# A change to a kernel

A Trainium2 kernel in raw Bass. Each change is traced through the code before it is run; then its result is given, and at the end why.

## The inputs

The reference program's inputs, by name, type and shape:

~~~text
x: float32 [8, 512, 256]
fside_16xSxS_0: float32 [16, 512, 512]
cond_64: float32 [8, 64]
mask_BxS_bk0: bool [8, 512]
L0_cond_g_in: float32 [256]
L0_cond_null_attn_bias: float32 [16]
L0_cond_Wq: float32 [256, 1024]
L0_cond_Wkv: float32 [256, 128]
L0_cond_Wo: float32 [1024, 256]
L0_cond_g_out: float32 [256]
L0_ffn_weight: float32 [256, 256]
L0_ffn_gate_w: float32 [8, 256]
L0_ffn_lora_U: float32 [8, 16, 256]
L0_ffn_lora_V: float32 [8, 256, 16]
~~~

## The kernel

This version passes the check below. Parts that the changes do not touch are left out, as marked.

~~~python
from contextlib import ExitStack
import concourse.bass as bass
from concourse import mybir
ALU = mybir.AluOpType
ACT = mybir.ActivationFunctionType
AX = mybir.AxisListType
F32 = mybir.dt.float32
BF16 = mybir.dt.bfloat16
U8 = mybir.dt.uint8
I32 = mybir.dt.int32
P = 128
B, N, D = 8, 512, 256
H, DH = 16, 64
INNER = H * DH
DC = D // P
MC = INNER // P
QT = N // P
E, R = 8, 16
EPS = 1e-5
SCALE = DH ** -0.5
FAR = 1e30
FW = D + E * R + E
PART = 4
class Layout:
    def __init__(self, late):
        self.late = late
        self.rounds = 1 if late else B
        self.preps = 2 if late else 1
        self.tiles = PART * self.preps
        self.nk = [P if late else P * (t + 1) for t in range(self.tiles)]
        self.k0 = [P * (t % PART) if late else 0 for t in range(self.tiles)]
        self.units = []
        for t in range(self.tiles):
            per = {P: 4, 2 * P: 2}.get(self.nk[t], 1)
            self.units += [(t, h, per) for h in range(0, H, per)]
        self.nu = len(self.units)
        self.first_side = 1 if late else 0
        self.sides = self.tiles + self.first_side
        self.batches = [[-1], [0, 1, 2, 3], [4, 5], [6, 7]] if late else [[0, 1, 2, 3]]
        self.last_unit = {(t, h // 8): u for u, (t, h, _) in enumerate(self.units)}
        self.side = {}
        u1 = {-1: -7, **{t: self.last_unit[t, 1] for t in range(self.tiles)}}
        for t in range(self.tiles):
            for hf in range(2):
                self.put(self.last_unit[t, hf], HALF_STAGES, t, hf)
        for t in range(-self.first_side, self.tiles):
            self.put(u1[t], TILE_STAGES, t, 0)
        self.pairs = []
        for k, batch in enumerate(self.batches):
            self.put(u1[batch[-1]], BATCH_STAGES, batch[-1], k)
            for m in range(0, len(batch), 2):
                self.put(u1[batch[-1]] + 2 * m, PAIR_STAGES, batch[-1], len(self.pairs))
                self.pairs.append((k, batch[m:m + 2]))
        self.steps = max(self.side) + 1
        self.order = [(n, x) for n in range(self.steps) for x in self.side.get(n, ())]
        self.x_uses = [x for _, x in self.order if x[0] in ("turn", "xtt", "tgt")]
        self.f_uses = [x for _, x in self.order if x[0] in ("ffn", "lora")]
    def put(self, start, stages, t, k):
        for lag, name in stages:
            pieces = self.side.setdefault(start + lag, [])
            pieces.append((name, t, k))
            pieces.sort(key=lambda x: (x[1], STAGE_ORDER.index(x[0]), x[2]))
    def at(self, n):
        return self.side.get(n, ())
HALF_STAGES = ((0, "delta"), (1, "p0"), (2, "den"), (4, "ctx"), (6, "turn"))
TILE_STAGES = ((7, "out"), (8, "out_end"), (9, "stat"), (10, "norm"), (11, "xtt"), (12, "ffn"), (13, "base"))
BATCH_STAGES = ((14, "gmax"), (15, "gexp"), (16, "gate"), (17, "tgt"))
PAIR_STAGES = ((18, "lora"), (19, "fin"))
STAGE_ORDER = [name for stages in (HALF_STAGES, TILE_STAGES, BATCH_STAGES, PAIR_STAGES) for _, name in stages]
def attention_ffn(nc, x_d, bias_d, cond_d, mask_d, g_in_d, nb_d, wq_d, wkv_d, wo_d, g_out_d,
                  w_d, gate_d, u_d, v_d, out_d):
    ctx = ExitStack()
    with ctx:
        def sb(name, shape, dt=F32):
            return ctx.enter_context(nc.sbuf_tensor(name, shape, dt))
        def bank(name):
            return ctx.enter_context(nc.psum_tensor(name, [P, 512], F32))
        def sem(name):
            return ctx.enter_context(nc.semaphore(name))
        x_all = sb("x_all", [P, B, QT, D])
        ident = sb("ident", [P, P])
        wq = sb("wq", [P, DC, INNER])
        wkk = sb("wkk", [P, DC, P])
        wvn = sb("wvn", [P, DC, DH + H])
        wo = sb("wo", [P, MC, D])
        wcat = sb("wcat", [P, DC, FW])
        vcat = sb("vcat", [P, D])
# ... lines 88 to 92 left out
        null_ctx = sb("null_ctx", [P, P])
        null_bias = sb("null_bias", [P, H])
# ... lines 95 to 100 left out
        xn_t = sb("xn_t", [P, DC, N])
# ... lines 102 to 110 left out
        attn_t = sb("attn_t", [P, MC, P])
# ... lines 112 to 134 left out
        o = [0]
        def carve(n):
            o[0] += n
            return big[:, o[0] - n:o[0]]
        bias_late = carve(H * P).rearrange("p (h k) -> p h k", h=H)
        q_late = carve(MC * N).rearrange("p (m n) -> p m n", m=MC)
        kt_late = carve(2 * N).rearrange("p (e n) -> p e n", e=2)
        xn_late = carve(PART * D).rearrange("p (j d) -> p j d", j=PART)
        lora_in_late = carve(PART * (FW - D)).rearrange("p (j n) -> p j n", j=PART)
        w_raw = carve(2 * D).rearrange("p (o d) -> p o d", o=2)
        u_raw = carve(D)
        gate_raw = carve(D)
        v_raw = carve(2 * E * R).rearrange("p (o n) -> p o n", o=2)
        wkv_raw = carve(DC * P).rearrange("p (c n) -> p c n", c=DC)
# ... lines 149 to 152 left out
        t_bank = bank("t_bank")
        c_bank = [bank("c_bank0"), bank("c_bank1")]
        x_bank = bank("x_bank")
        o_bank = bank("o_bank")
        f_bank = bank("f_bank")
        q_banks = s_bank + [t_bank, x_bank]
        xn_banks = [o_bank, f_bank]
        NAMES = """x_late_in0 x_late_in1 x_rest_in wq_in wkv_in small_in mask_in mask_late_in bias_masked_ready mask_zero g_in_in null_k_in bias_in bias_in0 bias_in1 bias_in2 bias_in3 wo_in ffn_in
            ident_zero ident_ready consts_ready wq_scaled wkk_ready wqk_ready null_q_ready bias_neg
            bias_ready mask_ready ffn_ps0 ffn_ps1 wcat_ready vcat_ps vcat_ready null_ctx_ready
            stats_done mv_done var_done rstd_done xn_done xnt_ps xnt_dve xnt_act k_ps kt_done v_ps v_done
            q_ps q_act q_dve s_ps scores_done exp_done t_ps probs_t_done pv_done
            delta_done p0_done den_done rden_done p0n_done null_part_done attn_mul_done attn_done
            x_ps x_read o_ps ostat_done omv_done ovar_done orstd_done xt_done
            f_ps f_read lora_in_done gmax_done gsub_done gexp_done gsum_done grec_done gate_done tg_done rest_done
            stored rest_stored wait_taken flag_max flag_ready""".split()
        s = {n: sem(n) for n in NAMES}
        def at(r, per, n):
            return r * per + n
        def held(eng, r):
            if not isinstance(r, int):
                eng.sem_inc(s["wait_taken"], 1)
        def q_of(p):
            return q_late if p else q_all
        def xn_of(L, t):
            return xn_late[:, t - PART, :] if t >= PART else xn[:, t, :]
        def lora_in_of(L, t0, n):
            if t0 >= PART:
                return lora_in_late[:, t0 - PART:t0 - PART + n, :]
            return lora_in[:, max(t0, 0):max(t0, 0) + n, :]
        def x_use(L, piece):
            return L.x_uses.index(piece)
        def f_use(L, piece):
            return L.f_uses.index(piece)
        def kt_of(p):
            return kt_late if p else kt_all
        block = ctx.enter_context(nc.Block())
        def sp_setup(eng):
            eng.dma_start(mask_row.rearrange("a b n -> a (b n)"),
                          mask_d.rearrange("(a b) n -> a (b n)", a=1)).then_inc(s["mask_in"], 16)
            for k in range(2):
                eng.dma_start(x_all[:, PART * k:PART * (k + 1), QT - 1, :],
                              x_d[PART * k:PART * (k + 1), (QT - 1) * P:, :].rearrange("b p d -> p b d")).then_inc(s[f"x_late_in{k}"], 16)
                if k == 0:
                    eng.dma_start(wkv_raw, wkv_d.rearrange("(c p) n -> p c n", c=DC)).then_inc(s["wkv_in"], 16)
                    eng.dma_start(wq[:, :, :], wq_d.rearrange("(c p) n -> p c n", c=DC)).then_inc(s["wq_in"], 16)
            eng.dma_start(bias_late, bias_d[:, (QT - 1) * P:, (QT - 1) * P:]
                          .rearrange("h p k -> p h k")).then_inc(s["bias_in"], 16)
            eng.dma_start(w_raw, w_d.rearrange("(o p) d -> p o d", p=P)).then_inc(s["ffn_in"], 16)
            eng.dma_start(u_raw, u_d.rearrange("e r d -> (e r) d")).then_inc(s["ffn_in"], 16)
            eng.dma_start(gate_raw[0:E, :], gate_d).then_inc(s["ffn_in"], 16)
            for c in range(2):
                eng.dma_start(v_raw[:, c, :].rearrange("p (e r) -> p e r", e=E),
                              v_d[:, c * P:(c + 1) * P, :].rearrange("e p r -> p e r")).then_inc(s["ffn_in"], 16)
            eng.dma_start(wo[:, :, :], wo_d.rearrange("(m p) n -> p m n", m=MC)).then_inc(s["wo_in"], 16)
            for b in range(B):
                eng.dma_start(x_all[:, b, 0:QT - 1, :],
                              x_d[b, 0:(QT - 1) * P, :].rearrange("(t p) d -> p t d", p=P)).then_inc(s["x_rest_in"], 16)
        def act_setup_dma(eng):
            with nc.allow_non_contiguous_dma("gains and the null value, one word a partition"):
                eng.dma_start(g_in[:, :], g_in_d.rearrange("(c p) -> p c", c=DC)).then_inc(s["g_in_in"], 16)
                eng.dma_start(null_k[:, :], cond_d[0:1, :].to_broadcast((P, DH))).then_inc(s["null_k_in"], 16)
                eng.dma_start(mask_late_raw, mask_d[:, (QT - 1) * P:].unsqueeze(0).to_broadcast((P, B, P))).then_inc(s["mask_late_in"], 16)
                eng.dma_start(null_bias[:, :], nb_d.rearrange("(a h) -> a h", a=1).to_broadcast((P, H))).then_inc(s["small_in"], 16)
                eng.dma_start(null_v[:, :], cond_d[1:2, :].to_broadcast((P, DH))).then_inc(s["small_in"], 16)
                for e in range(2):
                    eng.dma_start(null_vt[e * DH:(e + 1) * DH, :], cond_d[1:2, :].rearrange("a p -> p a")).then_inc(s["small_in"], 16)
                eng.dma_start(g_out[:, :], g_out_d.rearrange("(c p) -> p c", c=DC)).then_inc(s["small_in"], 16)
        SMALL = 5 * 16
        def pool_setup(eng):
            g = nc.gpsimd
            g.memset(ident[:, :], 0.0).then_inc(s["ident_zero"], 1)
            eng.wait_ge(s["ident_zero"], 1)
            g.affine_select(out=ident[:, :], in_=ident[:, :], compare_op=ALU.not_equal, fill=1.0, base=0,
                            pattern=[[-1, P]], channel_multiplier=1).then_inc(s["ident_ready"], 1)
            g.memset(pick[:, :], 0.0)
            g.memset(half[:, :], -0.5)
            g.memset(kt_all[:, :, :], 0.0)
            g.memset(kt_late, 0.0).then_inc(s["consts_ready"], 1)
            eng.wait_ge(s["consts_ready"], 1)
            g.memset(pick[0:1, :], 1.0).then_inc(s["consts_ready"], 1)
        def pool_null_key(eng):
            g = nc.gpsimd
            eng.wait_ge(s["null_k_in"], 16)
            for c in range(DC):
                eng.wait_ge(s["wq_scaled"], c + 1)
                g.tensor_tensor(wqk[:, c, :, :], wq[:, c, :].rearrange("p (h e) -> p h e", h=H),
                                null_k[:, None, :].to_broadcast((P, H, DH)), ALU.mult).then_inc(s["wqk_ready"], 1)
            eng.wait_ge(s["bias_neg"], 1)
            g.affine_select(out=bias_late, in_=bias_late, compare_op=ALU.is_ge, fill=FAR, base=0,
                            pattern=[[0, H], [-1, P]], channel_multiplier=1).then_inc(s["bias_ready"], 1)
        def pool_general_bias(eng):
            for j in range(QT):
                eng.wait_ge(s["bias_neg"], 2 + j)
                own = bias_all[j][:, :, j * P:(j + 1) * P]
                nc.gpsimd.affine_select(out=own, in_=own, compare_op=ALU.is_ge, fill=FAR, base=0,
                                        pattern=[[0, H], [-1, P]], channel_multiplier=1).then_inc(s["bias_ready"], 1)
        def pool_rstd(eng, L, r, p):
            ts = slice(PART * p, PART * (p + 1))
            eng.wait_ge(s["var_done"], at(r, L.preps, p + 1))
            nc.gpsimd.tensor_tensor(rstd[:, ts], mv[:, ts, 1], half[:, ts], ALU.pow).then_inc(s["rstd_done"], 1)
        def pool_mask(eng, u):
            t, h0, per = LATE.units[u]
            if u >= 8:
                eng.wait_ge(s["scores_done"], u - 7)
            nc.gpsimd.tensor_tensor(bias_masked[:, t % 2, h0:h0 + per, :], bias_late[:, h0:h0 + per, :],
                                    mask_late[:, t:t + 1, :].to_broadcast((P, per, P)), ALU.add).then_inc(s["bias_masked_ready"], 1)
        def pool_late_start(eng):
            pool_rstd(eng, LATE, 0, 0)
            pool_rstd(eng, LATE, 0, 1)
            pool_null_key(eng)
            eng.wait_ge(s["bias_ready"], 1)
            eng.wait_ge(s["mask_ready"], 1)
            for u in range(4):
                pool_mask(eng, u)
# ... lines 268 to 291 left out
        def dve_flag(eng):
            v = nc.vector
            words = mask_row.rearrange("a b n -> a (b n)").bitcast(I32).rearrange("a (b n) -> a b n", b=B)
            eng.wait_ge(s["mask_in"], 16)
            v.tensor_reduce(flag_f[0:1, :], words[:, :, 0:(QT - 1) * P // 4], axis=AX.XY, op=ALU.max).then_inc(s["flag_max"], 1)
            eng.wait_ge(s["flag_max"], 1)
            v.tensor_scalar(flag[0:1, :], flag_f[0:1, :], 1.0, None, ALU.min).then_inc(s["flag_ready"], 1)
        def dve_wkv(eng):
            v = nc.vector
            eng.wait_ge(s["g_in_in"], 16)
            eng.wait_ge(s["wkv_in"], 16)
            for c in range(DC):
                v.tensor_scalar(wkk[:, c, 0:DH], wkv_raw[:, c, 0:DH], g_in[:, c:c + 1], None, ALU.mult)
                v.tensor_scalar(wkk[:, c, DH:P], wkv_raw[:, c, 0:DH], g_in[:, c:c + 1], None, ALU.mult)
                last = v.tensor_scalar(wvn[:, c, 0:DH], wkv_raw[:, c, DH:P], g_in[:, c:c + 1], None, ALU.mult)
            last.then_inc(s["wkk_ready"], 1)
        def dve_wq(eng):
            eng.wait_ge(s["wq_in"], 16)
            for c in range(DC):
                nc.vector.tensor_scalar(wq[:, c, :], wq[:, c, :], g_in[:, c:c + 1], -SCALE, ALU.mult, ALU.mult).then_inc(s["wq_scaled"], 1)
        def dve_bias(eng):
            eng.wait_ge(s["bias_in"], 16)
            nc.vector.tensor_scalar(bias_late, bias_late, -1.0, None, ALU.mult).then_inc(s["bias_neg"], 1)
        def dve_mask_late(eng):
            eng.wait_ge(s["mask_late_in"], 16)
            nc.vector.tensor_scalar(mask_late, mask_late_raw, -FAR, FAR, ALU.mult, ALU.add).then_inc(s["mask_ready"], 1)
        def dve_null_q(eng):
            for c in range(DC):
                eng.wait_ge(s["wqk_ready"], c + 1)
                nc.vector.tensor_reduce(wvn[:, c, DH:DH + H], wqk[:, c, :, :], axis=AX.X, op=ALU.add).then_inc(s["null_q_ready"], 1)
        def dve_ffn(eng):
            v = nc.vector
            eng.wait_ge(s["small_in"], SMALL)
            v.tensor_copy(null_ctx[:, :], null_vt[:, 0:1].to_broadcast((P, P))).then_inc(s["null_ctx_ready"], 1)
            for c, bk in enumerate((o_bank, f_bank)):
                eng.wait_ge(s[f"ffn_ps{c}"], 1)
                v.tensor_scalar(wcat[:, c, :], bk[:, 0:FW], g_out[:, c:c + 1], None, ALU.mult).then_inc(s["wcat_ready"], 1)
            eng.wait_ge(s["vcat_ps"], 1)
            v.tensor_scalar(vcat[:, :], o_bank[:, 0:D], 1.0 / R, None, ALU.mult).then_inc(s["vcat_ready"], 1)
        def dve_general_setup(eng):
            v = nc.vector
            dve_wkv(eng)
            dve_wq(eng)
            dve_bias(eng)
            dve_null_q(eng)
            v.memset(mask_room[:, :], 0.0).then_inc(s["mask_zero"], 1)
            eng.wait_ge(s["mask_zero"], 1)
            v.tensor_scalar(mask_far[0:1, :, :], mask_row[:, :, :], -FAR, FAR, ALU.mult, ALU.add).then_inc(s["mask_ready"], 1)
            for k in range(2):
                eng.wait_ge(s[f"x_late_in{k}"], 16)
            eng.wait_ge(s["x_rest_in"], 16 * B)
        def dve_general_bias(eng):
            for j in range(QT):
                eng.wait_ge(s[f"bias_in{j}"], 16)
                nc.vector.tensor_scalar(bias_all[j], bias_all[j], -1.0, None, ALU.mult).then_inc(s["bias_neg"], 1)
        def dve_stats(eng, L, r, p):
            v = nc.vector
            ts = range(PART * p, PART * (p + 1))
            if L.late:
                eng.wait_ge(s[f"x_late_in{p}"], 16)
            for t in ts:
                xin = x_all[:, t, QT - 1, :] if L.late else x_all[:, r, t, :]
                v.bn_stats(stat[:, t, :], xin).then_inc(s["stats_done"], 1)
            for t in ts:
                eng.wait_ge(s["stats_done"], at(r, L.tiles, t + 1))
                held(eng, r)
                v.bn_aggr(mv[:, t, :], stat[:, t, :]).then_inc(s["mv_done"], 1)
            eng.wait_ge(s["mv_done"], at(r, L.tiles, ts[-1] + 1))
            v.tensor_scalar(mv[:, ts[0]:ts[-1] + 1, 1], mv[:, ts[0]:ts[-1] + 1, 1], EPS, None, ALU.add).then_inc(s["var_done"], 1)
        def dve_norm(eng, L, r, p):
            v = nc.vector
            eng.wait_ge(s["rstd_done"], at(r, L.preps, p + 1))
            for t in range(PART * p, PART * (p + 1)):
                xin = x_all[:, t, QT - 1, :] if L.late else x_all[:, r, t, :]
                v.tensor_scalar(xn_of(L, t), xin, mv[:, t, 0:1], rstd[:, t:t + 1], ALU.subtract, ALU.mult).then_inc(s["xn_done"], 1)
        def dve_project(eng, L, r, p, between=()):
            v = nc.vector
            eng.wait_ge(s["xnt_ps"], at(r, 2 * L.preps, 2 * p + 1))
            v.tensor_copy(xn_t[:, 0, :], xn_banks[0][:, :]).then_inc(s["xnt_dve"], 1)
            for m in range(1, MC, 2):
                eng.wait_ge(s["q_ps"], at(r, MC * L.preps, MC * p + m + 1))
                v.tensor_copy(q_of(p)[:, m, :], q_banks[m % 4][:, :]).then_inc(s["q_dve"], 1)
                if m // 2 < len(between):
                    between[m // 2](eng)
            eng.wait_ge(s["v_ps"], at(r, L.preps, p + 1))
            both = c_bank[1][:, 0:PART * (DH + H)].rearrange("p (j n) -> p j n", j=PART)
            v.tensor_copy(v_all[:, p, :, :], both[:, :, 0:DH])
            v.tensor_tensor(ns_all[:, p, :, :], both[:, :, DH:], null_bias[:, None, :].to_broadcast((P, PART, H)),
                            ALU.subtract).then_inc(s["v_done"], 1)
        def dve_late_start(eng):
            dve_stats(eng, LATE, 0, 0)
            dve_wkv(eng)
            dve_norm(eng, LATE, 0, 0)
            dve_wq(eng)
            dve_stats(eng, LATE, 0, 1)
            dve_norm(eng, LATE, 0, 1)
            dve_project(eng, LATE, 0, 0, (dve_mask_late, dve_bias, nothing_for, lambda e: (dve_null_q(e), dve_ffn(e))))
            dve_project(eng, LATE, 0, 1)
        def dve_rest(eng, b):
            if b == 0:
                eng.wait_ge(s["f_read"], f_use(LATE, ("lora", -1, 0)) + 1)
                eng.wait_ge(s["x_rest_in"], 16 * B)
            part = x_all[:, b, 0:QT - 1, :]
            nc.vector.tensor_tensor(part, part, y_null[:, None, :].to_broadcast((P, QT - 1, D)),
                                    ALU.add).then_inc(s["rest_done"], 1)
        def dve_round(eng, L, r):
            v = nc.vector
            for n in range(L.steps):
                for name, t, hf in L.at(n):
                    k = t + L.first_side
                    if name == "norm":
                        eng.wait_ge(s["orstd_done"], at(r, L.sides, k + 1))
                        v.tensor_scalar(xt[:, :], o_bank[:, 0:D], omv[:, 0:1], orstd[:, 0:1],
                                        ALU.subtract, ALU.mult).then_inc(s["xt_done"], 1)
                    if name == "base":
                        use = f_use(L, ("ffn", t, 0))
# ... lines 408 to 411 left out
                        else:
                            row = x_all[:, t, QT - 1, :] if L.late else x_all[:, r, t, :]
                            v.tensor_tensor(row, f_bank[:, 0:D], row, ALU.add).then_inc(s["f_read"], 1)
                    if name == "fin":
                        kb, pair = L.pairs[hf]
# ... lines 417 to 446 left out
                for name, t, hf in L.at(n):
# ... lines 448 to 481 left out
                    if name == "gmax":
                        eng.wait_ge(s["lora_in_done"], at(r, L.sides, L.first_side + batch[-1] + 1))
                        v.tensor_reduce(gate_1[:, 0, 0:nt], lin[:, :, E * R:], axis=AX.X, op=ALU.max).then_inc(s["gmax_done"], 1)
                        eng.wait_ge(s["gmax_done"], at(r, len(L.batches), hf + 1))
                        v.tensor_tensor(gate_s[:, 0, 0:nt, :], lin[:, :, E * R:], wide[:, 0].to_broadcast((P, nt, E)),
                                        ALU.subtract).then_inc(s["gsub_done"], 1)
                    if name == "gate":
                        eng.wait_ge(s["gexp_done"], at(r, len(L.batches), hf + 1))
                        v.tensor_reduce(gate_1[:, 1, 0:nt], gate_s[:, 1, 0:nt, :], axis=AX.X, op=ALU.add).then_inc(s["gsum_done"], 1)
                        eng.wait_ge(s["gsum_done"], at(r, len(L.batches), hf + 1))
                        v.reciprocal(gate_1[:, 2, 0:nt], gate_1[:, 1, 0:nt]).then_inc(s["grec_done"], 1)
                        eng.wait_ge(s["grec_done"], at(r, len(L.batches), hf + 1))
                        v.tensor_tensor(gate_s[:, 0, 0:nt, :], gate_s[:, 1, 0:nt, :], wide[:, 2].to_broadcast((P, nt, E)),
                                        ALU.mult).then_inc(s["gate_done"], 1)
                        eng.wait_ge(s["gate_done"], at(r, len(L.batches), hf + 1))
                        for b in range(nt):
                            last = v.tensor_tensor(tg[:, b, :].rearrange("p (e q) -> p e q", e=E),
                                                   lin[:, b, 0:E * R].rearrange("p (e q) -> p e q", e=E),
                                                   gate_s[:, 0, b, :].unsqueeze(2).to_broadcast((P, E, R)), ALU.mult)
                        last.then_inc(s["tg_done"], 1)
                if L.late and 12 <= n < 12 + B:
                    dve_rest(eng, n - 12)
        def act_round(eng, L, r):
            a = nc.scalar
            for p in range(L.preps):
                eng.wait_ge(s["xnt_ps"], at(r, 2 * L.preps, 2 * p + 2))
                a.activation(xn_t[:, 1, :], xn_banks[1][:, :], ACT.Copy).then_inc(s["xnt_act"], 1)
                eng.wait_ge(s["k_ps"], at(r, L.preps, p + 1))
                a.activation(kt_of(p)[0:DH, 0, :], c_bank[0][0:DH, :], ACT.Copy)
                a.activation(kt_of(p)[DH:P, 1, :], c_bank[0][DH:P, :], ACT.Copy).then_inc(s["kt_done"], 1)
                for m in range(0, MC, 2):
                    eng.wait_ge(s["q_ps"], at(r, MC * L.preps, MC * p + m + 1))
                    a.activation(q_of(p)[:, m, :], q_banks[m % 4][:, :], ACT.Copy).then_inc(s["q_act"], 1)
            for n in range(L.steps):
                for piece in L.at(n - 1):
                    name, t, hf = piece
                    if name in ("turn", "xtt", "tgt"):
                        eng.wait_ge(s["x_ps"], at(r, len(L.x_uses), x_use(L, piece) + 1))
                        if name == "turn":
                            to, w = attn_t[:, 4 * hf:4 * hf + 4, :], 4
                        elif name == "xtt":
                            to, w = xt_t[:, :, :], DC
                        else:
                            w = len(L.batches[hf])
                            to = tg_t[:, 0:w, :]
                        a.activation(to, x_bank[:, 0:w * P].rearrange("p (m q) -> p m q", m=w), ACT.Copy).then_inc(s["x_read"], 1)
                if 2 <= n < L.nu + 2:
                    u = n - 2
                    w = L.units[u][2] * L.nk[L.units[u][0]]
                    if u >= 2:
                        eng.wait_ge(s["pv_done"], at(r, L.nu, u - 1))
                    eng.wait_ge(s["t_ps"], at(r, L.nu, u + 1))
                    a.activation(probs_t[:, u % 2, 0:w], t_bank[:, 0:w], ACT.Copy).then_inc(s["probs_t_done"], 1)
                if n < L.nu:
                    t, h0, per = L.units[n]
                    nk = L.nk[t]
                    eng.wait_ge(s["scores_done"], at(r, L.nu, n + 1))
                    for i in range(per):
                        h = h0 + i
                        slot = probs[:, n % 3, i * nk:(i + 1) * nk]
                        last = a.activation(slot, slot, ACT.Exp, bias=neg_max[:, t % 2, h:h + 1], scale=-1.0,
                                            accum_out=sums[:, t % 2, h:h + 1])
                    last.then_inc(s["exp_done"], 1)
                for name, t, hf in L.at(n):
                    i, k, piece = 2 * t + hf, t + L.first_side, (name, t, hf)
                    if name == "p0":
                        eng.wait_ge(s["delta_done"], at(r, 2 * L.tiles, i + 1))
                        a.activation(small[:, 1, hf, :], small[:, 0, hf, :], ACT.Exp).then_inc(s["p0_done"], 1)
                    if name == "gexp":
                        nt = len(L.batches[hf])
                        eng.wait_ge(s["gsub_done"], at(r, len(L.batches), hf + 1))
                        a.activation(gate_s[:, 1, 0:nt, :], gate_s[:, 0, 0:nt, :], ACT.Exp).then_inc(s["gexp_done"], 1)
        def pe_setup(eng):
            pe = nc.tensor
            eng.wait_ge(s["ffn_in"], 16 * 5)
            for c, bk in enumerate((o_bank, f_bank)):
                cols = slice(c * P, (c + 1) * P)
                for o2 in range(2):
                    pe.transpose(bk[:, o2 * P:(o2 + 1) * P], w_raw[:, o2, cols], ident[:, :])
                pe.transpose(bk[:, D:D + P], u_raw[:, cols], ident[:, :])
                pe.transpose(bk[:, D + P:FW], gate_raw[0:E, cols], ident[0:E, 0:E]).then_inc(s[f"ffn_ps{c}"], 1)
            eng.wait_ge(s["wcat_ready"], 1)
            pe.transpose(o_bank[:, 0:P], v_raw[:, 0, :], ident[:, :])
            pe.transpose(o_bank[:, P:D], v_raw[:, 1, :], ident[:, :]).then_inc(s["vcat_ps"], 1)
        def pe_project(eng, L, r, first):
            pe = nc.tensor
            if first:
                eng.wait_ge(s["ident_ready"], 1)
            for p in range(L.preps):
                if p:
                    eng.wait_ge(s["vcat_ready"], 1)
                    eng.wait_ge(s["wcat_ready"], 2)
                    eng.wait_ge(s["xnt_dve"], at(r, L.preps, p))
                    eng.wait_ge(s["xnt_act"], at(r, L.preps, p))
                for c in range(DC):
                    for j in range(PART):
                        if c == 0:
                            eng.wait_ge(s["xn_done"], at(r, L.tiles, PART * p + j + 1))
                        last = pe.transpose(xn_banks[c][:, j * P:(j + 1) * P], xn_of(L, PART * p + j)[:, c * P:(c + 1) * P], ident[:, :])
                    last.then_inc(s["xnt_ps"], 1)
                eng.wait_ge(s["xnt_dve"], at(r, L.preps, p + 1))
                eng.wait_ge(s["xnt_act"], at(r, L.preps, p + 1))
                if first and p == 0:
                    eng.wait_ge(s["wkk_ready"], 1)
                if p:
                    eng.wait_ge(s["kt_done"], at(r, L.preps, p))
                for c in range(DC):
                    last = pe.matmul(c_bank[0][:, :], wkk[:, c, :], xn_t[:, c, :], start=(c == 0), stop=(c == DC - 1))
                last.then_inc(s["k_ps"], 1)
                for m in range(MC):
                    if first and p == 0 and m == 0:
                        eng.wait_ge(s["wq_scaled"], DC)
                    if m >= 4 or p:
                        eng.wait_ge(s["q_dve" if m % 2 else "q_act"], at(r, 4 * L.preps, 4 * p + m // 2 - 1))
                    for c in range(DC):
                        last = pe.matmul(q_banks[m % 4][:, :], wq[:, c, m * P:(m + 1) * P], xn_t[:, c, :],
                                         start=(c == 0), stop=(c == DC - 1))
                    last.then_inc(s["q_ps"], 1)
                if first and p == 0:
                    pe_setup(eng)
                    eng.wait_ge(s["null_q_ready"], DC)
                if p:
                    eng.wait_ge(s["v_done"], at(r, L.preps, p))
                for j in range(PART):
                    for c in range(DC):
                        last = pe.matmul(c_bank[1][:, j * (DH + H):(j + 1) * (DH + H)], xn_t[:, c, j * P:(j + 1) * P],
                                         wvn[:, c, :], start=(c == 0), stop=(c == DC - 1))
                last.then_inc(s["v_ps"], 1)
        def pe_round(eng, L, r, first):
            pe = nc.tensor
            eng.wait_ge(s["q_act"], at(r, 4 * L.preps, 4 * L.preps))
            eng.wait_ge(s["q_dve"], at(r, 4 * L.preps, 4 * L.preps))
            eng.wait_ge(s["kt_done"], at(r, L.preps, L.preps))
            eng.wait_ge(s["v_done"], at(r, L.preps, L.preps))
            if first:
                if not L.late:
                    eng.wait_ge(s["mask_ready"], 1)
                eng.wait_ge(s["consts_ready"], 2)
                eng.wait_ge(s["null_ctx_ready"], 1)
                eng.wait_ge(s["vcat_ready"], 1)
                eng.wait_ge(s["wcat_ready"], 2)
                eng.wait_ge(s["wo_in"], 16)
            def free_x(piece):
                if x_use(L, piece):
                    eng.wait_ge(s["x_read"], at(r, len(L.x_uses), x_use(L, piece)))
            def free_f(piece):
                if f_use(L, piece):
                    eng.wait_ge(s["f_read"], at(r, len(L.f_uses), f_use(L, piece)))
            for n in range(L.steps):
# ... lines 631 to 657 left out
                if 3 <= n < L.nu + 3:
# ... lines 659 to 661 left out
                    if h0 % 8 == 0 and t:
                        eng.wait_ge(s["attn_mul_done"], at(r, 2 * L.tiles, 2 * (t - 1) + h0 // 8 + 1))
                    eng.wait_ge(s["probs_t_done"], at(r, L.nu, u + 1))
                    for i in range(per):
# ... lines 666 to 671 left out
                for name, t, hf in L.at(n):
                    i, k, piece = 2 * t + hf, t + L.first_side, (name, t, hf)
                    if name == "turn":
                        free_x(piece)
                        eng.wait_ge(s["attn_done"], at(r, 2 * L.tiles, i + 1))
                        for m in range(4):
                            last = pe.transpose(x_bank[:, m * P:(m + 1) * P], attn[:, hf, m * P:(m + 1) * P], ident[:, :])
                        last.then_inc(s["x_ps"], 1)
                    if name in ("out", "out_end"):
                        if t >= 0:
                            eng.wait_ge(s["x_read"], at(r, len(L.x_uses), x_use(L, ("turn", t, name == "out_end")) + 1))
                        if name == "out" and k:
                            eng.wait_ge(s["xt_done"], at(r, L.sides, k))
                        for m in range(4) if name == "out" else range(4, MC):
                            last = pe.matmul(o_bank[:, 0:D], null_ctx[:, :] if t < 0 else attn_t[:, m, :], wo[:, m, :],
                                             start=(m == 0), stop=(m == MC - 1))
                        if name == "out_end":
                            last.then_inc(s["o_ps"], 1)
                    if name == "xtt":
                        free_x(piece)
                        eng.wait_ge(s["xt_done"], at(r, L.sides, k + 1))
                        for c in range(DC):
# ... lines 694 to 715 left out
        LATE, ALL = Layout(True), Layout(False)
        def sp_general_bias(eng):
            eng.wait_ge(s["bias_ready"], 1)
            eng.wait_ge(s["vcat_ready"], 1)
            eng.wait_ge(s["null_q_ready"], DC)
            eng.wait_ge(s["mask_late_in"], 16)
            eng.wait_ge(s["consts_ready"], 2)
            for j in range(QT):
                eng.dma_start(bias_all[j], bias_d[:, j * P:(j + 1) * P, 0:(j + 1) * P]
                              .rearrange("h p k -> p h k")).then_inc(s[f"bias_in{j}"], 16)
# ... lines 726 to 743 left out
        def paths(eng, late, general, body, finish=lambda L: None):
            eng.wait_ge(s["flag_ready"], 1)
            early = eng.value_load(flag[0:1, 0:1], min_val=0, max_val=1)
            with eng.If(early == 0):
                late()
                body(LATE, 0, True)
                finish(LATE)
            with eng.Else():
                general()
                body(ALL, 0, True)
                with eng.Fori(1, B) as r:
                    body(ALL, r, False)
                finish(ALL)
        def nothing():
            pass
        def nothing_for(eng):
            pass
        @block.sync
        def _(sp):
            sp_setup(sp)
            paths(sp, nothing, lambda: sp_general_bias(sp), lambda L, r, first: sp_round(sp, L, r),
                  lambda L: sp.wait_ge(s["stored"], 16 * (B + B // 2 if L.late else B * QT // 2)))
        @block.gpsimd
        def _(pool):
            pool_setup(pool)
            paths(pool, lambda: pool_late_start(pool), lambda: pool_null_key(pool),
                  lambda L, r, first: (
                      None if L.late else (pool_rstd(pool, L, r, 0), pool_general_bias(pool) if first else None),
                      pool_round(pool, L, r)))
        @block.scalar
        def _(act):
            act_setup_dma(act)
            paths(act, nothing, nothing, lambda L, r, first: act_round(act, L, r))
        @block.vector
        def _(dve):
            dve_flag(dve)
            paths(dve, lambda: dve_late_start(dve), lambda: dve_general_setup(dve), lambda L, r, first: (
                None if L.late else (dve_stats(dve, L, r, 0), dve_norm(dve, L, r, 0),
                                     dve_project(dve, L, r, 0, (nothing_for, nothing_for, nothing_for, dve_ffn) if first else ()),
                                     dve_general_bias(dve) if first else None),
                dve_round(dve, L, r)))
        @block.tensor
        def _(pe):
            paths(pe, nothing, nothing, lambda L, r, first: (
                pe_project(pe, L, r, first), pe_round(pe, L, r, first)))
_INS = ["x", "fside_16xSxS_0", "cond_64", "mask_BxS_bk0", "L0_cond_g_in", "L0_cond_null_attn_bias", "L0_cond_Wq",
        "L0_cond_Wkv", "L0_cond_Wo", "L0_cond_g_out", "L0_ffn_weight", "L0_ffn_gate_w", "L0_ffn_lora_U",
        "L0_ffn_lora_V"]
def kernel(**inputs):
    import numpy as np
# ... lines 794 to 798 left out
    for name in _INS:
        a = np.ascontiguousarray(inputs[name])
        arrays[f"in_{name}"] = a
        args.append(nc.dram_tensor(f"in_{name}", a.shape, mb.dt.from_np(a.dtype), kind="ExternalInput").ap())
    args.append(nc.dram_tensor("out", (B, N, D), mb.dt.float32, kind="ExternalOutput").ap())
# ... lines 804 to 807 left out
~~~

## The check

Each version is built for the chip and then run in the instruction-level simulator with its race detector on. The run must end, and the outputs must be finite and agree with the reference within bounds. A version can fail by a data race, a semaphore race, a deadlock, NaN or inf, wrong values, a read of memory that it has not written, or a refusal by the build. The simulator fills memory that was never written with NaN and refuses most reads of bytes that still belong to an earlier tile. The race detector takes semaphore waits and drains, with what follows from them, as order. Queue order serves between TensorE's matmuls and transposes, except in the row-tile case below; on another engine it does not order a compute instruction's write after an earlier compute instruction's read, whatever the distance. It also counts as data races, when nothing orders them, two engines on one PSUM bank and 32-partition quadrant, reads included; two matmuls from different row tiles of one tiling mode into one bank and quadrant; and two Pool instructions in which different Q7 cores both read or both write the same 16 partitions, the cores being counted from each operand's start partition. A wait on an engine's compute instruction covers its earlier compute instructions. Most reads of SBUF or PSUM bytes last written under another tensor's name are refused, padding included.

## Change 1, to the kernel above

~~~diff
--- before.py
+++ after.py
@@ -21,6 +21,7 @@
 FAR = 1e30
 FW = D + E * R + E
 PART = 4
+WARM = 16
 class Layout:
     def __init__(self, late):
         self.late = late
@@ -139,6 +140,8 @@
         bias_late = carve(H * P).rearrange("p (h k) -> p h k", h=H)
         q_late = carve(MC * N).rearrange("p (m n) -> p m n", m=MC)
         kt_late = carve(2 * N).rearrange("p (e n) -> p e n", e=2)
+        xn_t_late = carve(DC * N).rearrange("p (c n) -> p c n", c=DC)
+        wo_sum = carve(D)
         xn_late = carve(PART * D).rearrange("p (j d) -> p j d", j=PART)
         lora_in_late = carve(PART * (FW - D)).rearrange("p (j n) -> p j n", j=PART)
         w_raw = carve(2 * D).rearrange("p (o d) -> p o d", o=2)
@@ -159,7 +162,7 @@
         xn_banks = [o_bank, f_bank]
         NAMES = """x_late_in0 x_late_in1 x_rest_in wq_in wkv_in small_in mask_in mask_late_in bias_masked_ready mask_zero g_in_in null_k_in bias_in bias_in0 bias_in1 bias_in2 bias_in3 wo_in ffn_in
             ident_zero ident_ready consts_ready wq_scaled wkk_ready wqk_ready null_q_ready bias_neg
-            bias_ready mask_ready ffn_ps0 ffn_ps1 wcat_ready vcat_ps vcat_ready null_ctx_ready
+            bias_ready mask_ready ffn_ps0 ffn_ps1 wcat_ready vcat_ps vcat_ready null_ctx_ready wo_sum_ready
             stats_done mv_done var_done rstd_done xn_done xnt_ps xnt_dve xnt_act k_ps kt_done v_ps v_done
             q_ps q_act q_dve s_ps scores_done exp_done t_ps probs_t_done pv_done
             delta_done p0_done den_done rden_done p0n_done null_part_done attn_mul_done attn_done
@@ -184,18 +187,20 @@
             return L.x_uses.index(piece)
         def f_use(L, piece):
             return L.f_uses.index(piece)
+        def xn_t_of(p):
+            return xn_t_late if p else xn_t
         def kt_of(p):
             return kt_late if p else kt_all
         block = ctx.enter_context(nc.Block())
+        def x_late_load(eng, k):
+            eng.dma_start(x_all[:, PART * k:PART * (k + 1), QT - 1, :],
+                          x_d[PART * k:PART * (k + 1), (QT - 1) * P:, :].rearrange("b p d -> p b d")).then_inc(s[f"x_late_in{k}"], 16)
         def sp_setup(eng):
             eng.dma_start(mask_row.rearrange("a b n -> a (b n)"),
                           mask_d.rearrange("(a b) n -> a (b n)", a=1)).then_inc(s["mask_in"], 16)
-            for k in range(2):
-                eng.dma_start(x_all[:, PART * k:PART * (k + 1), QT - 1, :],
-                              x_d[PART * k:PART * (k + 1), (QT - 1) * P:, :].rearrange("b p d -> p b d")).then_inc(s[f"x_late_in{k}"], 16)
-                if k == 0:
-                    eng.dma_start(wkv_raw, wkv_d.rearrange("(c p) n -> p c n", c=DC)).then_inc(s["wkv_in"], 16)
-                    eng.dma_start(wq[:, :, :], wq_d.rearrange("(c p) n -> p c n", c=DC)).then_inc(s["wq_in"], 16)
+            eng.dma_start(wkv_raw, wkv_d.rearrange("(c p) n -> p c n", c=DC)).then_inc(s["wkv_in"], 16)
+            eng.dma_start(wq[:, :, :], wq_d.rearrange("(c p) n -> p c n", c=DC)).then_inc(s["wq_in"], 16)
+            x_late_load(eng, 1)
             eng.dma_start(bias_late, bias_d[:, (QT - 1) * P:, (QT - 1) * P:]
                           .rearrange("h p k -> p h k")).then_inc(s["bias_in"], 16)
             eng.dma_start(w_raw, w_d.rearrange("(o p) d -> p o d", p=P)).then_inc(s["ffn_in"], 16)
@@ -209,6 +214,7 @@
                 eng.dma_start(x_all[:, b, 0:QT - 1, :],
                               x_d[b, 0:(QT - 1) * P, :].rearrange("(t p) d -> p t d", p=P)).then_inc(s["x_rest_in"], 16)
         def act_setup_dma(eng):
+            x_late_load(eng, 0)
             with nc.allow_non_contiguous_dma("gains and the null value, one word a partition"):
                 eng.dma_start(g_in[:, :], g_in_d.rearrange("(c p) -> p c", c=DC)).then_inc(s["g_in_in"], 16)
                 eng.dma_start(null_k[:, :], cond_d[0:1, :].to_broadcast((P, DH))).then_inc(s["null_k_in"], 16)
@@ -319,15 +325,19 @@
             for c in range(DC):
                 eng.wait_ge(s["wqk_ready"], c + 1)
                 nc.vector.tensor_reduce(wvn[:, c, DH:DH + H], wqk[:, c, :, :], axis=AX.X, op=ALU.add).then_inc(s["null_q_ready"], 1)
-        def dve_ffn(eng):
+            eng.wait_ge(s["small_in"], SMALL)
+        def dve_wcat(eng):
             v = nc.vector
-            eng.wait_ge(s["small_in"], SMALL)
             v.tensor_copy(null_ctx[:, :], null_vt[:, 0:1].to_broadcast((P, P))).then_inc(s["null_ctx_ready"], 1)
             for c, bk in enumerate((o_bank, f_bank)):
                 eng.wait_ge(s[f"ffn_ps{c}"], 1)
                 v.tensor_scalar(wcat[:, c, :], bk[:, 0:FW], g_out[:, c:c + 1], None, ALU.mult).then_inc(s["wcat_ready"], 1)
+        def dve_vcat(eng):
             eng.wait_ge(s["vcat_ps"], 1)
-            v.tensor_scalar(vcat[:, :], o_bank[:, 0:D], 1.0 / R, None, ALU.mult).then_inc(s["vcat_ready"], 1)
+            nc.vector.tensor_scalar(vcat[:, :], o_bank[:, 0:D], 1.0 / R, None, ALU.mult).then_inc(s["vcat_ready"], 1)
+        def dve_wo_sum(eng):
+            eng.wait_ge(s["wo_in"], 16)
+            nc.vector.tensor_reduce(wo_sum, wo[:, :, :].rearrange("p m n -> p n m"), axis=AX.X, op=ALU.add).then_inc(s["wo_sum_ready"], 1)
         def dve_general_setup(eng):
             v = nc.vector
             dve_wkv(eng)
@@ -364,10 +374,11 @@
             for t in range(PART * p, PART * (p + 1)):
                 xin = x_all[:, t, QT - 1, :] if L.late else x_all[:, r, t, :]
                 v.tensor_scalar(xn_of(L, t), xin, mv[:, t, 0:1], rstd[:, t:t + 1], ALU.subtract, ALU.mult).then_inc(s["xn_done"], 1)
+        def dve_rows(eng, L, r, p):
+            eng.wait_ge(s["xnt_ps"], at(r, 2 * L.preps, 2 * p + 1))
+            nc.vector.tensor_copy(xn_t_of(p)[:, 0, :], xn_banks[0][:, :]).then_inc(s["xnt_dve"], 1)
         def dve_project(eng, L, r, p, between=()):
             v = nc.vector
-            eng.wait_ge(s["xnt_ps"], at(r, 2 * L.preps, 2 * p + 1))
-            v.tensor_copy(xn_t[:, 0, :], xn_banks[0][:, :]).then_inc(s["xnt_dve"], 1)
             for m in range(1, MC, 2):
                 eng.wait_ge(s["q_ps"], at(r, MC * L.preps, MC * p + m + 1))
                 v.tensor_copy(q_of(p)[:, m, :], q_banks[m % 4][:, :]).then_inc(s["q_dve"], 1)
@@ -382,11 +393,13 @@
             dve_stats(eng, LATE, 0, 0)
             dve_wkv(eng)
             dve_norm(eng, LATE, 0, 0)
+            dve_rows(eng, LATE, 0, 0)
             dve_wq(eng)
             dve_stats(eng, LATE, 0, 1)
             dve_norm(eng, LATE, 0, 1)
-            dve_project(eng, LATE, 0, 0, (dve_mask_late, dve_bias, nothing_for, lambda e: (dve_null_q(e), dve_ffn(e))))
-            dve_project(eng, LATE, 0, 1)
+            dve_project(eng, LATE, 0, 0, (dve_null_q, lambda e: (dve_rows(e, LATE, 0, 1), dve_mask_late(e)), dve_bias, nothing_for))
+            dve_wcat(eng)
+            dve_project(eng, LATE, 0, 1, (nothing_for, dve_vcat, dve_wo_sum, nothing_for))
         def dve_rest(eng, b):
             if b == 0:
                 eng.wait_ge(s["f_read"], f_use(LATE, ("lora", -1, 0)) + 1)
@@ -503,15 +516,19 @@
                     dve_rest(eng, n - 12)
         def act_round(eng, L, r):
             a = nc.scalar
+            def rows(p):
+                eng.wait_ge(s["xnt_ps"], at(r, 2 * L.preps, 2 * p + 2))
+                a.activation(xn_t_of(p)[:, 1, :], xn_banks[1][:, :], ACT.Copy).then_inc(s["xnt_act"], 1)
+            rows(0)
             for p in range(L.preps):
-                eng.wait_ge(s["xnt_ps"], at(r, 2 * L.preps, 2 * p + 2))
-                a.activation(xn_t[:, 1, :], xn_banks[1][:, :], ACT.Copy).then_inc(s["xnt_act"], 1)
                 eng.wait_ge(s["k_ps"], at(r, L.preps, p + 1))
                 a.activation(kt_of(p)[0:DH, 0, :], c_bank[0][0:DH, :], ACT.Copy)
                 a.activation(kt_of(p)[DH:P, 1, :], c_bank[0][DH:P, :], ACT.Copy).then_inc(s["kt_done"], 1)
                 for m in range(0, MC, 2):
                     eng.wait_ge(s["q_ps"], at(r, MC * L.preps, MC * p + m + 1))
                     a.activation(q_of(p)[:, m, :], q_banks[m % 4][:, :], ACT.Copy).then_inc(s["q_act"], 1)
+                    if m == 2 and p + 1 < L.preps:
+                        rows(p + 1)
             for n in range(L.steps):
                 for piece in L.at(n - 1):
                     name, t, hf = piece
@@ -551,62 +568,83 @@
                         nt = len(L.batches[hf])
                         eng.wait_ge(s["gsub_done"], at(r, len(L.batches), hf + 1))
                         a.activation(gate_s[:, 1, 0:nt, :], gate_s[:, 0, 0:nt, :], ACT.Exp).then_inc(s["gexp_done"], 1)
-        def pe_setup(eng):
+        def pe_warm(eng):
+            eng.wait_ge(s["ident_ready"], 1)
+            for _ in range(WARM):
+                nc.tensor.matmul(t_bank[:, 0:P], ident[:, :], ident[:, :], start=True, stop=True)
+        def pe_wcat(eng, L):
             pe = nc.tensor
             eng.wait_ge(s["ffn_in"], 16 * 5)
+            eng.wait_ge(s["xnt_dve"], L.preps)
+            eng.wait_ge(s["xnt_act"], L.preps)
             for c, bk in enumerate((o_bank, f_bank)):
                 cols = slice(c * P, (c + 1) * P)
                 for o2 in range(2):
                     pe.transpose(bk[:, o2 * P:(o2 + 1) * P], w_raw[:, o2, cols], ident[:, :])
                 pe.transpose(bk[:, D:D + P], u_raw[:, cols], ident[:, :])
                 pe.transpose(bk[:, D + P:FW], gate_raw[0:E, cols], ident[0:E, 0:E]).then_inc(s[f"ffn_ps{c}"], 1)
+        def pe_vcat(eng):
+            pe = nc.tensor
             eng.wait_ge(s["wcat_ready"], 1)
             pe.transpose(o_bank[:, 0:P], v_raw[:, 0, :], ident[:, :])
             pe.transpose(o_bank[:, P:D], v_raw[:, 1, :], ident[:, :]).then_inc(s["vcat_ps"], 1)
+        def pe_turn_rows(eng, L, r, p):
+            pe = nc.tensor
+            if p:
+                eng.wait_ge(s["xnt_dve"], at(r, L.preps, p))
+                eng.wait_ge(s["xnt_act"], at(r, L.preps, p))
+            for c in range(DC):
+                for j in range(PART):
+                    if c == 0:
+                        eng.wait_ge(s["xn_done"], at(r, L.tiles, PART * p + j + 1))
+                    last = pe.transpose(xn_banks[c][:, j * P:(j + 1) * P], xn_of(L, PART * p + j)[:, c * P:(c + 1) * P], ident[:, :])
+                last.then_inc(s["xnt_ps"], 1)
+        def pe_keys(eng, L, r, p, first):
+            eng.wait_ge(s["xnt_dve"], at(r, L.preps, p + 1))
+            eng.wait_ge(s["xnt_act"], at(r, L.preps, p + 1))
+            if first and p == 0:
+                eng.wait_ge(s["wkk_ready"], 1)
+            if p:
+                eng.wait_ge(s["kt_done"], at(r, L.preps, p))
+            for c in range(DC):
+                last = nc.tensor.matmul(c_bank[0][:, :], wkk[:, c, :], xn_t_of(p)[:, c, :], start=(c == 0), stop=(c == DC - 1))
+            last.then_inc(s["k_ps"], 1)
+        def pe_queries(eng, L, r, p, ms, first):
+            for m in ms:
+                if m >= 4 or p:
+                    eng.wait_ge(s["q_dve" if m % 2 else "q_act"], at(r, 4 * L.preps, 4 * p + m // 2 - 1))
+                for c in range(DC):
+                    if first and p == 0 and m == 0:
+                        eng.wait_ge(s["wq_scaled"], c + 1)
+                    last = nc.tensor.matmul(q_banks[m % 4][:, :], wq[:, c, m * P:(m + 1) * P], xn_t_of(p)[:, c, :],
+                                            start=(c == 0), stop=(c == DC - 1))
+                last.then_inc(s["q_ps"], 1)
+        def pe_values(eng, L, r, p, first):
+            if first and p == 0:
+                eng.wait_ge(s["null_q_ready"], DC)
+            if p:
+                eng.wait_ge(s["v_done"], at(r, L.preps, p))
+            for j in range(PART):
+                for c in range(DC):
+                    last = nc.tensor.matmul(c_bank[1][:, j * (DH + H):(j + 1) * (DH + H)], xn_t_of(p)[:, c, j * P:(j + 1) * P],
+                                            wvn[:, c, :], start=(c == 0), stop=(c == DC - 1))
+            last.then_inc(s["v_ps"], 1)
         def pe_project(eng, L, r, first):
-            pe = nc.tensor
-            if first:
-                eng.wait_ge(s["ident_ready"], 1)
             for p in range(L.preps):
-                if p:
-                    eng.wait_ge(s["vcat_ready"], 1)
-                    eng.wait_ge(s["wcat_ready"], 2)
-                    eng.wait_ge(s["xnt_dve"], at(r, L.preps, p))
-                    eng.wait_ge(s["xnt_act"], at(r, L.preps, p))
-                for c in range(DC):
-                    for j in range(PART):
-                        if c == 0:
-                            eng.wait_ge(s["xn_done"], at(r, L.tiles, PART * p + j + 1))
-                        last = pe.transpose(xn_banks[c][:, j * P:(j + 1) * P], xn_of(L, PART * p + j)[:, c * P:(c + 1) * P], ident[:, :])
-                    last.then_inc(s["xnt_ps"], 1)
-                eng.wait_ge(s["xnt_dve"], at(r, L.preps, p + 1))
-                eng.wait_ge(s["xnt_act"], at(r, L.preps, p + 1))
+                if p == 0:
+                    pe_turn_rows(eng, L, r, 0)
+                pe_keys(eng, L, r, p, first)
+                pe_queries(eng, L, r, p, range(MC // 2), first)
+                if p + 1 < L.preps:
+                    pe_turn_rows(eng, L, r, p + 1)
+                if first and p == L.preps - 1:
+                    pe_vcat(eng) if L.late else None
+                pe_queries(eng, L, r, p, range(MC // 2, MC), first)
+                pe_values(eng, L, r, p, first)
                 if first and p == 0:
-                    eng.wait_ge(s["wkk_ready"], 1)
-                if p:
-                    eng.wait_ge(s["kt_done"], at(r, L.preps, p))
-                for c in range(DC):
-                    last = pe.matmul(c_bank[0][:, :], wkk[:, c, :], xn_t[:, c, :], start=(c == 0), stop=(c == DC - 1))
-                last.then_inc(s["k_ps"], 1)
-                for m in range(MC):
-                    if first and p == 0 and m == 0:
-                        eng.wait_ge(s["wq_scaled"], DC)
-                    if m >= 4 or p:
-                        eng.wait_ge(s["q_dve" if m % 2 else "q_act"], at(r, 4 * L.preps, 4 * p + m // 2 - 1))
-                    for c in range(DC):
-                        last = pe.matmul(q_banks[m % 4][:, :], wq[:, c, m * P:(m + 1) * P], xn_t[:, c, :],
-                                         start=(c == 0), stop=(c == DC - 1))
-                    last.then_inc(s["q_ps"], 1)
-                if first and p == 0:
-                    pe_setup(eng)
-                    eng.wait_ge(s["null_q_ready"], DC)
-                if p:
-                    eng.wait_ge(s["v_done"], at(r, L.preps, p))
-                for j in range(PART):
-                    for c in range(DC):
-                        last = pe.matmul(c_bank[1][:, j * (DH + H):(j + 1) * (DH + H)], xn_t[:, c, j * P:(j + 1) * P],
-                                         wvn[:, c, :], start=(c == 0), stop=(c == DC - 1))
-                last.then_inc(s["v_ps"], 1)
+                    pe_wcat(eng, L)
+            if first and not L.late:
+                pe_vcat(eng)
         def pe_round(eng, L, r, first):
             pe = nc.tensor
             eng.wait_ge(s["q_act"], at(r, 4 * L.preps, 4 * L.preps))
@@ -682,9 +720,15 @@
                             eng.wait_ge(s["x_read"], at(r, len(L.x_uses), x_use(L, ("turn", t, name == "out_end")) + 1))
                         if name == "out" and k:
                             eng.wait_ge(s["xt_done"], at(r, L.sides, k))
-                        for m in range(4) if name == "out" else range(4, MC):
-                            last = pe.matmul(o_bank[:, 0:D], null_ctx[:, :] if t < 0 else attn_t[:, m, :], wo[:, m, :],
-                                             start=(m == 0), stop=(m == MC - 1))
+                        if t < 0:
+                            ms = ()
+                            if name == "out_end":
+                                eng.wait_ge(s["wo_sum_ready"], 1)
+                                last = pe.matmul(o_bank[:, 0:D], null_ctx[:, :], wo_sum, start=True, stop=True)
+                        else:
+                            ms = range(4) if name == "out" else range(4, MC)
+                        for m in ms:
+                            last = pe.matmul(o_bank[:, 0:D], attn_t[:, m, :], wo[:, m, :], start=(m == 0), stop=(m == MC - 1))
                         if name == "out_end":
                             last.then_inc(s["o_ps"], 1)
                     if name == "xtt":
@@ -779,11 +823,12 @@
             dve_flag(dve)
             paths(dve, lambda: dve_late_start(dve), lambda: dve_general_setup(dve), lambda L, r, first: (
                 None if L.late else (dve_stats(dve, L, r, 0), dve_norm(dve, L, r, 0),
-                                     dve_project(dve, L, r, 0, (nothing_for, nothing_for, nothing_for, dve_ffn) if first else ()),
-                                     dve_general_bias(dve) if first else None),
+                                     dve_rows(dve, L, r, 0), dve_project(dve, L, r, 0),
+                                     (dve_wcat(dve), dve_vcat(dve), dve_general_bias(dve)) if first else None),
                 dve_round(dve, L, r)))
         @block.tensor
         def _(pe):
+            pe_warm(pe)
             paths(pe, nothing, nothing, lambda L, r, first: (
                 pe_project(pe, L, r, first), pe_round(pe, L, r, first)))
 _INS = ["x", "fside_16xSxS_0", "cond_64", "mask_BxS_bk0", "L0_cond_g_in", "L0_cond_null_attn_bias", "L0_cond_Wq",
~~~

### Trace

1. Diff in order.
- `WARM = 16`.
- `xn_t_late` (1024 words) and `wo_sum` (256 words) are carved from `big`, moving the later carves.
- `wo_sum_ready` and `xn_t_of` are added.
- The load of `x_all` late half 0 moves to the ACT queue, and half 1 follows `wkv_raw` and `wq` on SP.
- The `small_in` wait moves into `dve_null_q`. `dve_ffn` splits into `dve_wcat` and `dve_vcat`, and `dve_wo_sum` is new.
- `dve_rows` leaves `dve_project`, and the late-start order changes.
- ACT `rows(1)` runs after its m=2 copy of p=0.
- PE gets `pe_warm` on `t_bank`, and `pe_project` is split and interleaved.
- The null-side `out` becomes one matmul with `wo_sum`.
- The general path calls rows, project, wcat, vcat, bias.

2. Space. The printed carves were 2048+4096+1024+1024+544+512+256+256+256+256 = 10272 words. They grow by 1280 words, or 5 KiB, inside `big`. Its size and the carves of lines 149 to 152 are left out. General `bias_all` needs 16*128*(1+2+3+4) = 20480 words; if it lies in `big`, 11552 plus the hidden carves has room. No total can be formed beyond that.

3. Could the shifted carves break the overlay in the general path? `sp_general_bias` waits for `bias_ready`, `vcat_ready`, `null_q_ready`, `mask_late_in` and `consts_ready` before loading. `vcat_ready` follows `vcat_ps`, which covers every PE read of `w_raw`, `u_raw`, `gate_raw` and `v_raw`. `null_q_ready` follows the DVE reads of `wkv_raw`. The two new carves are not touched in that path. The waits do not depend on offsets.

4. Loads. `x_late_in0` is incremented only by the ACT DMA, 16 in all, and `x_late_in1` only by SP. `dve_stats` or `dve_general_setup` waits for each. Each load keeps its own semaphore, as the Trainium skill's DMA page asks of transfers in flight.

5. `pe_warm` waits for `ident_ready`, then writes `t_bank[:, 0:128]` 16 times. The next user is query m=2, on PE with start=True, and no other engine reads `t_bank` before `q_ps`. Dropping the wait from `pe_project` loses nothing, since warm-up precedes it on the same queue.

6. Late p=0 on PE. `pe_turn_rows(0)` needs `xn_done` 1..4. DVE supplies them through stats0, wkv and norm0, while Pool supplies `rstd_done` 1. `dve_rows` p=0 waits `xnt_ps` 1 and ACT waits 2. Keys need `xnt_dve` 1, `xnt_act` 1 and `wkk_ready` 1, all incremented earlier in those queues. Query m=0 waits `wq_scaled` 1 for c=0 and 2 for c=1, so every later m finds both chunks scaled.

7. Does `pe_turn_rows(1)` overwrite a bank being read? It waits `xnt_dve` 1 and `xnt_act` 1, so `o_bank` and `f_bank` have been copied. It needs `xn_done` 5..8, and norm1 precedes `dve_project` on DVE. No cycle starts there. Rows1 waits `xnt_ps` 3 on DVE and 4 on ACT, and writes `xn_t_late`, so `xn_t` is still intact for p=0 queries 4..7 and values.

8. Query banks for p=0. m=4 waits `q_act` 1, m=5 `q_dve` 1, m=6 `q_act` 2, m=7 `q_dve` 2. ACT has copied m=0 and m=2 before it blocks in `rows(1)`, and PE issued those transposes earlier. DVE copies m=1, runs null_q, copies m=3, then waits for `xnt_ps` 3. Null_q needs `wqk_ready` 1 and 2 from Pool, which needs only `null_k_in` and `wq_scaled`. Pool asks for `bias_neg` after both `wqk` products, so the later `dve_bias` causes no circle.

9. The moved `small_in` wait ends `dve_null_q`, before the `null_bias` read in `dve_project` and before `null_vt` and `g_out` in `dve_wcat`. It holds on both paths, because general setup also calls `dve_null_q`.

10. `pe_wcat` waits `ffn_in` 80, `xnt_dve` 2 and `xnt_act` 2, so both banks are free of rows1. DVE finishes project0 with `v_ps` 1, which PE issued before it, then waits `ffn_ps0` and `ffn_ps1`. Each read of a bank starts after that bank's last setup transpose.

11. p=1. Keys wait `xnt_dve` 2 and `kt_done` 1. Queries m=0..3 wait `q_act` 3, `q_dve` 3, `q_act` 4, `q_dve` 4, which are the copies of p=0 m=4,5,6,7. `pe_vcat` waits `wcat_ready` 1, so `o_bank` has been read. DVE copies m=1 and m=3, then runs `dve_vcat` on `vcat_ps`. PE m=4..7 waits 5, 5, 6, 6; the `q_dve` 6 copy precedes `dve_vcat`. `dve_wo_sum` blocks only on a DMA. Values wait `v_done` 1, set by the second DVE read of `c_bank[1]`.

12. ACT writes `kt_late` after Pool zeroed it: the memset precedes `rstd_done` on Pool, and `k_ps` follows through `xn_done`. That chain survives the split.

13. Null side: is the factoring right? `null_ctx` is the same for all eight m, so the sum of null_ctx^T wo[m] equals null_ctx^T times the sum of wo[m]. The reduce views `wo` as [128, 256, 8] and gives [128, 256], fp32, in SBUF. The matmul [128,128] by [128,256] fits one bank with start and stop both set. `wo_sum_ready` has its one increment and a wait before the read. `last` is assigned at `out_end` before `o_ps`. `out` with t=-1 issues nothing, and `pe_round` already waited `vcat_ready` for `o_bank`. Rounding differs only slightly.

14. General path. PE: rows, keys, queries, values, `pe_wcat` (`xnt_dve` and `xnt_act` 1), `pe_vcat`. DVE: rows, project, wcat, vcat, then bias. SP starts `bias_all` after `vcat_ready`, before DVE needs it. In later rounds the DVE write to `xn_t` waits on an `xnt_ps` increment that covers the previous round's PE reads. `pe_wcat` and `pe_vcat` run only in round 0, so their constant thresholds suit.

15. Parts of `dve_round`, `pe_round`, `sp_round`, `pool_round` and `kernel` are left out; the verdict does not rest on them. The riskiest new access is the early turn of rows 4..7 into `o_bank` and `f_bank`, closed by `eng.wait_ge(s["xnt_dve"], at(r, L.preps, p))` and its ACT twin. No fault was found, so a pass is forecast.

Verdict before the run: it passes the check (chance of passing: 88 in 100).

### Result

The version passed the check.

## Why change 1 passed

A near version failed with a data race:

~~~text
RaceCondition: Single-core race (core 0)
READ(null_bias) without proper synchronization with prior op WRITE(null_bias) that updates small_in to 16, but this READ only waited on small_in >= 0. The prior op is SDMA packets on HWDGE queue of Activation (qActDynamicHW) engines 0,1,2,3,4,5,6,7,8,9,10,11,12,13,14,15 (#4 on engine 0).
Prior Instruction I-552 : ACT DMACopy out=[dt.float32@null_bias_set:[[16, 128], [1, 16]]] in=[dt.float32@in_L0_cond_null_attn_bias_set:[[0, 128], [1, 16]]] queue=qActDynamicHW mode=Copy oob_is_err=True cce_op=AluOpType.bypass single_packet=False ant_dge_precooked=True  update:S[small_in]+=16
[cut]
~~~

From that version to this one:

~~~diff
--- before.py
+++ after.py
@@ -326,7 +326,7 @@
                 eng.wait_ge(s["wqk_ready"], c + 1)
                 nc.vector.tensor_reduce(wvn[:, c, DH:DH + H], wqk[:, c, :, :], axis=AX.X, op=ALU.add).then_inc(s["null_q_ready"], 1)
+            eng.wait_ge(s["small_in"], SMALL)
         def dve_wcat(eng):
             v = nc.vector
-            eng.wait_ge(s["small_in"], SMALL)
             v.tensor_copy(null_ctx[:, :], null_vt[:, 0:1].to_broadcast((P, P))).then_inc(s["null_ctx_ready"], 1)
             for c, bk in enumerate((o_bank, f_bank)):
~~~

The place most easily broken is the DVE read of `null_bias` at the end of `dve_project`: `null_bias[:, None, :].to_broadcast((P, PART, H))`. In the kernel before change 1, `dve_ffn` carried `eng.wait_ge(s["small_in"], SMALL)` and ran as a `between` entry, so the wait preceded that read. Change 1 splits `dve_ffn` and calls `dve_wcat` only after the first `dve_project`, on both paths.

The near version left the wait in `dve_wcat`. Its message says `READ(null_bias)` waited only on `small_in >= 0`, against ACT DMA I-552. The reading instruction is cut off; it is likely the first `dve_project`'s `tensor_tensor`.

The passing version puts the wait at the end of `dve_null_q`. The late path calls that as the first `between` entry; the general path calls it in `dve_general_setup`. `SMALL` is 80: five DMAs of 16, for `null_bias`, `null_v`, two halves of `null_vt`, and `g_out`. The full count therefore means all five have landed. The message reports the missing wait, and the DMA page of the Trainium skill gives the rule: only the full increment means the data has landed. ACT issues these DMAs before its branch, so the earlier wait forms no cycle.

The trace in hindsight. The forecast was right. Step 9 decided it: it placed the moved `small_in` wait before the `null_bias` read in `dve_project` and before `null_vt` and `g_out` in `dve_wcat`, on both paths. The near version's race confirms that this placement matters.

One clause of step 8 is too narrow: it says that Pool's `wqk` products need only `null_k_in` and `wq_scaled`, but in `pool_late_start` both `pool_rstd` calls, with their waits on `var_done` 1 and 2, come first on the same queue. DVE increments both in `dve_stats` before the first `dve_project`, so the conclusion that there is no circle stands. Step 15 named the early turn of rows 4..7 as the riskiest access.

Step 2 left the total of `big` open because its size and some carves are left out; the pass settles that the build accepts it. Step 15 set aside the left-out parts of the rounds; the pass found no fault there in the simulator. Chip behaviour is not run.

To carry over. When a setup helper that holds a DMA wait is split or moved later, list every read on that engine which relied on the wait, including reads in other helpers, and check on each path that the full-count wait still comes first.
